# Layer-norm reciprocal deviation moved from GpSimd to ScalarE as Ln and Exp, with a new stage order for the attention and routing pipeline and a paired final sum

A Trainium2 kernel in raw Bass, reviewed for correctness before it was run.

## The reference

~~~python
import numpy as np
import jax
import jax.numpy as jnp
def _softmax(x, axis=-1):
    return jax.nn.softmax(x, axis=axis)
def _gelu(x):
    return jax.nn.gelu(x, approximate=True)
def _silu(x):
    return jax.nn.silu(x)
def _sigmoid(x):
    return jax.nn.sigmoid(x)
def _layernorm(x, axis=-1, eps=1e-05):
    m = jnp.mean(x, axis=axis, keepdims=True)
    v = jnp.var(x, axis=axis, keepdims=True)
    return (x - m) / jnp.sqrt(v + eps)
def _scatter_add(tgt, idx, src, axis=0):
    return tgt.at[idx].add(src)
def _segment_sum(src, seg, n):
    return jax.ops.segment_sum(src, seg, n)
kernel_name = 'mk_seq_preln_d1_jaxref_r8_30cbd6'
def setup_inputs(seed: int=0):
    np.random.seed(seed)
    _w = jnp.asarray
    def _L0_attn_setup():
        import jax, jax.numpy as jnp
        import numpy as np
        DIM = 128
        B, N = (8, 512)
        EPS = 1e-06
        key = jax.random.key(seed)
        k1, k2, k3, k4 = jax.random.split(key, 4)
        x = jax.random.normal(k1, (B, N, DIM), dtype=jnp.float32)
        s = 1.0 / np.sqrt(DIM)
        W_qkv = jax.random.uniform(k2, (3 * DIM, DIM), jnp.float32, -s, s)
        W_out = jax.random.uniform(k3, (DIM, DIM), jnp.float32, -s, s)
        b_out = jax.random.uniform(k4, (DIM,), jnp.float32, -s, s)
        return {'x': x, 'W_qkv': W_qkv, 'W_out': W_out, 'b_out': b_out}
    _L0_attn_in = _L0_attn_setup()
    def _L0_ffn_setup():
        import math
        import jax, jax.numpy as jnp
        from jax import lax
        import numpy as np
        E = 16
        K = 2
        CF = 1.25
        key = jax.random.key(seed)
        k0, k1, k2, k3, k4 = jax.random.split(key, 5)
        B, S, D, H = (2, 256, 128, 128)
        scale = 0.02
        return {'x': jax.random.normal(k0, (B, S, D), dtype=jnp.float32), 'router_w': jax.random.normal(k1, (D, E), dtype=jnp.float32) * scale, 'gate_w': jax.random.normal(k2, (E, D, H), dtype=jnp.float32) * scale, 'up_w': jax.random.normal(k3, (E, D, H), dtype=jnp.float32) * scale, 'down_w': jax.random.normal(k4, (E, H, D), dtype=jnp.float32) * scale}
    _L0_ffn_in = _L0_ffn_setup()
    _d = {'L0_attn_x': _L0_attn_in['x'], 'L0_attn_W_qkv': _L0_attn_in['W_qkv'], 'L0_attn_W_out': _L0_attn_in['W_out'], 'L0_attn_b_out': _L0_attn_in['b_out'], 'L0_ffn_router_w': _L0_ffn_in['router_w'], 'L0_ffn_gate_w': _L0_ffn_in['gate_w'], 'L0_ffn_up_w': _L0_ffn_in['up_w'], 'L0_ffn_down_w': _L0_ffn_in['down_w']}
    _x0 = _d['L0_attn_x']
    _d['L0_attn_x'] = jax.random.normal(jax.random.fold_in(jax.random.key(seed), 1), (16, 256, 128), dtype=_x0.dtype)
    del _x0
    return _d
def reference(L0_attn_x, L0_attn_W_qkv, L0_attn_W_out, L0_attn_b_out, L0_ffn_router_w, L0_ffn_gate_w, L0_ffn_up_w, L0_ffn_down_w):
    def _L0_attn_ref(x, W_qkv, W_out, b_out):
        import jax, jax.numpy as jnp
        import numpy as np
        DIM = 128
        B, N = (8, 512)
        EPS = 1e-06
        qkv = jnp.einsum('bnd,ed->bne', x, W_qkv)
        q, k, v = jnp.split(qkv, 3, axis=-1)
        q = jax.nn.relu(q) + EPS
        k = jax.nn.relu(k) + EPS
        kv = jnp.einsum('bnd,bne->bde', k, v)
        z = 1.0 / (jnp.einsum('bnd,bd->bn', q, k.sum(axis=1)) + EPS)
        attn = jnp.einsum('bnd,bde,bn->bne', q, kv, z)
        return jnp.einsum('bne,fe->bnf', attn, W_out) + b_out
    def _L0_ffn_ref(x, router_w, gate_w, up_w, down_w):
        import math
        import jax, jax.numpy as jnp
        from jax import lax
        import numpy as np
        E = 16
        K = 2
        CF = 1.25
        B, S, D = x.shape
        xf = x.reshape(-1, D)
        T = B * S
        capacity = max(1, math.ceil(T * K / E * CF))
        Cbuf = K * capacity
        logits = xf @ router_w
        probs = jax.nn.softmax(logits, axis=-1)
        w, idx = lax.top_k(probs, K)
        oh = jax.nn.one_hot(idx, E, dtype=w.dtype)
        rank = jnp.cumsum(oh, axis=0) - oh
        myrank = jnp.sum(rank * oh, axis=-1)
        keep = myrank < capacity
        w = jnp.where(keep, w, 0.0)
        flat_e = idx.reshape(-1)
        flat_w = w.reshape(-1)
        keep_f = keep.reshape(-1)
        tok = jnp.repeat(jnp.arange(T, dtype=jnp.int32), K)
        ohk = jax.nn.one_hot(flat_e, E, dtype=jnp.int32) * keep_f[:, None].astype(jnp.int32)
        pos = jnp.cumsum(ohk, axis=0) - ohk
        slot = jnp.sum(pos * ohk, axis=-1)
        e_idx = jnp.where(keep_f, flat_e, E)
        dispatch = jnp.full((E + 1, Cbuf), T, dtype=jnp.int32).at[e_idx, slot].set(tok)
        wbuf = jnp.zeros((E + 1, Cbuf), dtype=w.dtype).at[e_idx, slot].set(flat_w)
        dispatch = dispatch[:E]
        wbuf = wbuf[:E]
        x_pad = jnp.concatenate([xf, jnp.zeros((1, D), xf.dtype)], axis=0)
        xe = x_pad[dispatch]
        gate = jnp.einsum('ecd,edh->ech', xe, gate_w)
        up = jnp.einsum('ecd,edh->ech', xe, up_w)
        hidden = jax.nn.silu(gate) * up
        out = jnp.einsum('ech,ehd->ecd', hidden, down_w)
        out = out * wbuf[:, :, None]
        combined = jnp.zeros((T + 1, D), dtype=xf.dtype).at[dispatch.reshape(-1)].add(out.reshape(-1, D))
        return combined[:T].reshape(B, S, D)
    x = L0_attn_x
    x = x + _L0_attn_ref(_layernorm(x, axis=-1), L0_attn_W_qkv, L0_attn_W_out, L0_attn_b_out)
    x = x + _L0_ffn_ref(_layernorm(x, axis=-1), L0_ffn_router_w, L0_ffn_gate_w, L0_ffn_up_w, L0_ffn_down_w)
    return x
_drawn_inputs = setup_inputs
def setup_inputs(seed=0):
    import zlib
    import numpy as np
    out = dict(_drawn_inputs(seed))
    spreads = {}
    factors = {'L0_ffn_router_w': 8.0, 'L0_ffn_gate_w': 8.0, 'L0_ffn_up_w': 8.0, 'L0_ffn_down_w': 8.0}
    for name, (base, spread) in spreads.items():
        noise = np.random.default_rng([zlib.crc32(name.encode()), seed]).standard_normal(out[name].shape)
        drawn = base * np.exp(spread * noise) if base else spread * noise
        out[name] = jnp.asarray(drawn.astype(out[name].dtype))
    for name, factor in factors.items():
        out[name] = (out[name] * factor).astype(out[name].dtype)
    return out
~~~

## The kernel before

This version passed the check below.

Parts that the change does not touch are left out, as marked.

~~~python
import concourse.bass as bass
from concourse import mybir
from concourse.alu_op_type import AluOpType as ALU
from contextlib import ExitStack
def linear_attention_moe(nc, x, w_qkv, w_out, b_out, router_w, gate_w, up_w, down_w,
                         xbuf, y2, out):
    F32, BF16 = mybir.dt.float32, mybir.dt.bfloat16
    I32, U32 = mybir.dt.int32, mybir.dt.uint32
    ACT = mybir.ActivationFunctionType
    AX = mybir.AxisListType.X
    P = 128
    NB, N, D = x.shape
    TB = N // P
    NT = NB * TB
    E = router_w.shape[1]
    K = 2
    CAP = -(-NB * N * K * 5 // (E * 4))
    BLK = 256
    A = BLK // P
    MAXB = -(-K * CAP // BLK)
    PITCH = MAXB * BLK + BLK
    SPARE = E * PITCH
    U = 4
    MINTURNS = 3
    SPARES = MINTURNS * U - CAP * K // BLK
    DROPPED = SPARE + SPARES * BLK
    MAXN = K * NB * N // BLK + E
    MAXN += -MAXN % U
    NTOK = NB * N
    W = D + 4
    FIRST, TOKEN = D, D + 1
    R = 4
    AHEAD = 3
    ATT_EPS, LN_EPS = 1e-6, 1e-5
    with ExitStack() as ctx:
        def sb(name, shape, dt=F32):
            return ctx.enter_context(nc.sbuf_tensor(name, shape, dt))
        def sem(name):
            return ctx.enter_context(nc.semaphore(name))
        banks = [ctx.enter_context(nc.psum_tensor(f"bank{i}", [P, 512], F32)) for i in range(8)]
# ... lines 41 to 48 left out
        rw_sb = sb("rw_sb", [P, E])
        gu_sb = sb("gu_sb", [P, E + 1, 2 * D])
        dn_sb = sb("dn_sb", [P, E + 1, D])
        ident = sb("ident", [P, P])
        ones_row = sb("ones_row", [1, P])
        ones_col = sb("ones_col", [P, 1])
        ones_bf = sb("ones_bf", [P, P], BF16)
        before = sb("before", [P, P], BF16)
        tri_f = sb("tri_f", [P, P])
        minus_half = sb("minus_half", [P, R, 2, TB])
        eps_col = sb("eps_col", [P, 1])
        tok_i = sb("tok_i", [P, NT], I32)
        tok_f = sb("tok_f", [P, NT])
        blk_i = sb("blk_i", [P, MAXN], I32)
        blk_f = sb("blk_f", [P, MAXN])
        blkrow_f = sb("blkrow_f", [P, MAXN])
        iota_i = sb("iota_i", [P, 3, E], I32)
        iota_e = sb("iota_e", [P, E])
        base_e = sb("base_e", [P, E])
# ... lines 68 to 71 left out
        xs = sb("xs", [P, NT, D])
        xa = sb("xa", [P, NT, D])
        slots = sb("slots", [P, NT * K], U32)
        oh = sb("oh", [P, NT, K, E], BF16)
        kept = sb("kept", [P, NT, K])
        wts = sb("wts", [P, NT, K])
        st1 = sb("st1", [P, R, TB, 6])
        st2 = sb("st2", [P, R, TB, 6])
        mv = sb("mv", [P, R, 2, TB, 2])
        ve = sb("ve", [P, R, 2, TB])
        rs = sb("rs", [P, R, 2, TB])
        nb = sb("nb", [P, R, 2, TB])
        xn = sb("xn", [P, R, TB, D])
        xnT = sb("xnT", [P, R, N])
        qk = sb("qk", [P, R, 2 * N])
        gs = sb("gs", [P, R, 2 * D + 1])
        den = sb("den", [P, R, TB])
        zz = sb("zz", [P, R, TB])
        xf = sb("xf", [P, R, TB, W])
# ... lines 91 to 130 left out
        G = 4
# ... lines 132 to 134 left out
        d_gu, d_dn = sem("d_gu"), sem("d_dn")
        d_x = [sem(f"d_x{i}") for i in range(4)]
        d_zero = sem("d_zero")
        d_spare = sem("d_spare")
        c_tail = sem("c_tail")
        c_pool = sem("c_pool")
        c_dve = sem("c_dve")
        c_w = sem("c_w")
        c_wc = sem("c_wc")
        names = ("st1 ag1 ve rs nb xn T cT QK qr qk G gT M ms O den zz xb x1 st2 ag2 xf T2 cT2 R lmax lsub ex "
                 "mx ix esum rec wraw oh s1 s2 rank rsel p1 pos psel red kept slotk slots tags").split()
        S = {n: sem("a_" + n) for n in names}
        d_sc = [sem(f"d_sc{i}") for i in range(R)]
        t_names = "cnt_ps cnt cnt2 tail more nblk cum skip done blocks eblk skipped skips tables"
        T = {n: sem("t_" + n) for n in t_names.split()}
        d_tail = sem("d_tail")
        d_xe = [sem(f"d_xe{i}") for i in range(U)]
        d_ye = [sem(f"d_ye{i}") for i in range(U)]
        b_names = "guw xeT_ps xeT gu_ps sg hT y_ps ye second dst seen_ye seen_gu".split()
        B = {n: sem("b_" + n) for n in b_names}
# ... lines 155 to 165 left out
        XQ = NT // 4
        def run(steps, order):
            for s in steps:
                for stage, lag in order:
                    if 0 <= s - lag < NB:
                        stage(s - lag)
        STEPS = range(-1, NB + 5)
# ... lines 173 to 179 left out
        def _(sp):
# ... lines 181 to 189 left out
            sp.dma_start(dn_sb[:, 0:E, :], down_w.rearrange("e h d -> h e d")).then_inc(d_dn, 16)
            sp.wait_ge(c_pool, 2)
            sp.wait_ge(c_tail, 2)
            for i in range(SPARES):
# ... lines 194 to 202 left out
            for i in range(4):
                sp.wait_ge(d_sc[i], 4 * NT * K)
            def load(b, u, again):
                if again:
# ... lines 207 to 221 left out
            for g in range(NT // G):
                sp.wait_ge(f_out, G * (g + 1))
                sp.dma_start(out_t[:, G * g:G * g + G, :], xa[:, G * g:G * g + G, :]).then_inc(d_out, 16)
            sp.wait_ge(d_out, 16 * (NT // G))
        @block.gpsimd
        def _(pool):
            nc.gpsimd.memset(zeros[:, :], 0.0).then_inc(c_pool, 1)
            nc.gpsimd.memset(tailrows[:, :, :], 0.0).then_inc(c_pool, 1)
            nc.gpsimd.memset(ident[:, :], 0.0).then_inc(c_pool, 1)
            nc.gpsimd.memset(tri_f[:, :], 1.0).then_inc(c_pool, 1)
            nc.gpsimd.memset(minus_half[:, :, :, :], -0.5).then_inc(c_pool, 1)
            nc.gpsimd.iota(iota_i[:, 0, :], pattern=[[1, E]], base=0, channel_multiplier=0).then_inc(c_pool, 1)
            nc.gpsimd.iota(iota_i[:, 1, :], pattern=[[PITCH, E]], base=0, channel_multiplier=0).then_inc(c_pool, 1)
            nc.gpsimd.iota(tok_i[:, :], pattern=[[P, NT]], base=0, channel_multiplier=1).then_inc(c_pool, 1)
            nc.gpsimd.iota(blk_i[:, :], pattern=[[1, MAXN]], base=0, channel_multiplier=0).then_inc(c_pool, 1)
            nc.gpsimd.iota(steps_i[:, :], pattern=[[BLK, MAXB]], base=0, channel_multiplier=0).then_inc(c_pool, 1)
            pool.wait_ge(c_pool, 10)
            nc.gpsimd.memset(tailrows[:, :, FIRST:FIRST + 1], -1.0).then_inc(c_tail, 1)
            nc.gpsimd.memset(tailrows[:, :, TOKEN:TOKEN + 1], float(K * NTOK)).then_inc(c_tail, 1)
            nc.gpsimd.affine_select(out=ident[:, :], in_=ident[:, :], compare_op=ALU.not_equal, fill=1.0,
                                    base=0, pattern=[[-1, P]], channel_multiplier=1).then_inc(c_pool, 1)
            nc.gpsimd.affine_select(out=tri_f[:, :], in_=tri_f[:, :], compare_op=ALU.is_gt, fill=0.0,
                                    base=0, pattern=[[1, P]], channel_multiplier=-1).then_inc(c_pool, 1)
            def inverse_deviation(g, first, kinds):
                a, b = first % R, g % R + 1
                nc.gpsimd.tensor_scalar(ve[:, a:b, kinds, :], mv[:, a:b, kinds, :, 1], LN_EPS, None, ALU.add).then_inc(S["ve"], 1)
                pool.wait_ge(S["ve"], g + 2)
                nc.gpsimd.tensor_tensor(rs[:, a:b, kinds, :], ve[:, a:b, kinds, :], minus_half[:, a:b, kinds, :],
                                        ALU.pow).then_inc(S["rs"], 1)
            def rs_of(g):
                pool.wait_ge(S["ag2"], g + 1)
                if g + AHEAD < NB:
                    pool.wait_ge(S["ag1"], g + AHEAD + 1)
                inverse_deviation(g, g, slice(0, 2 if g + AHEAD < NB else 1))
            def scatter_rows(c):
                def stage(g):
                    if c == 0:
                        pool.wait_ge(S["slots"], g + 1)
                        pool.wait_ge(S["tags"], g + 1)
                    j = c // K
                    col = (TB * g + j) * K + c % K
                    nc.gpsimd.indirect_dma_start(
                        out=xbuf, out_offset=bass.IndirectOffsetOnAxis(ap=slots[:, col:col + 1], axis=0),
                        in_=xf[:, g % R, j, :], in_offset=None,
                        bounds_check=SPARE - 1, oob_is_err=False).then_inc(d_sc[g % R], 16)
                return stage
            pool.wait_ge(S["ag1"], AHEAD)
            inverse_deviation(-1, -AHEAD, slice(1, 2))
            run(STEPS, [(scatter_rows(0), 4), (scatter_rows(1), 4), (rs_of, 2), (scatter_rows(2), 4), (scatter_rows(3), 4)])
            pool.wait_ge(T["tables"], 1)
            turns = pool.value_load(turns_i[0:1, 0:1], min_val=0, max_val=MAXN // U - MINTURNS) + MINTURNS
            pool.wait_ge(d_zero, 16)
            def scatter(b, u):
                pool.wait_ge(B["dst"], b + 1)
                pool.sem_inc(B["seen_ye"], 1)
                pool.wait_ge(B["ye"], b + 1)
                pool.sem_inc(B["seen_ye"], 1)
                for a in range(A):
# ... lines 280 to 286 left out
            for u in range(U):
                pool.wait_ge(d_ye[u], 16 * A * turns)
                pool.sem_inc(B["seen_ye"], 1)
            pool.sem_inc(y_all, 1)
        @block.scalar
        def _(act):
            act.wait_ge(c_w, 1)
            nc.scalar.activation(wqT[:, :], banks[0][:, 0:D], ACT.Copy)
            nc.scalar.activation(wkT[:, :], banks[0][:, D:2 * D], ACT.Copy)
            nc.scalar.activation(woT[:, :], banks[0][:, 2 * D:3 * D], ACT.Copy)
            nc.scalar.activation(bias_bc[:, :], banks[0][:, 3 * D:4 * D], ACT.Copy).then_inc(c_wc, 1)
            act.wait_ge(c_w, 2)
            nc.scalar.activation(wvo[:, :], banks[2][:, 0:D], ACT.Copy).then_inc(c_wc, 1)
            def cast(name, src, g, out, psum):
                act.wait_ge(S[src], g + 1)
                nc.scalar.activation(out, psum, ACT.Copy).then_inc(S[name], 1)
            def xn_of(q):
                act.wait_ge(S["nb"], 1 if q < AHEAD else q - AHEAD + 2)
                r = (q - AHEAD) % R
                for j in range(TB):
                    ins = nc.scalar.activation(xn[:, q % R, j, :], xs[:, TB * q + j, :], ACT.Identity,
                                               bias=nb[:, r, 1, j:j + 1], scale=rs[:, r, 1, j:j + 1])
                ins.then_inc(S["xn"], 1)
            def xnT_copy(q):
                cast("cT", "T", q, xnT[:, q % R, :], banks[0][:, 0:N])
            def relu(q):
                act.wait_ge(S["QK"], q + 1)
                nc.scalar.activation(qk[:, q % R, :], banks[1][:, :], ACT.Relu).then_inc(S["qr"], 1)
            def relu_eps(q):
                act.wait_ge(S["qr"], q + 1)
                nc.scalar.activation(qk[:, q % R, :], qk[:, q % R, :], ACT.Identity, bias=eps_col[:, :]).then_inc(S["qk"], 1)
            def g_copy(q):
                cast("gT", "G", q, gs[:, q % R, 0:D + 1], banks[2][:, 0:D + 1])
            def m_copy(q):
                cast("ms", "M", q, gs[:, q % R, D + 1:], banks[3][:, 0:D])
            def xf_of(g):
                act.wait_ge(S["nb"], g + 2)
                if g >= R:
                    act.wait_ge(d_sc[g % R], 16 * TB * K * (g // R))
                for j in range(TB):
                    ins = nc.scalar.activation(xf[:, g % R, j, 0:D], xa[:, TB * g + j, :], ACT.Identity,
                                               bias=nb[:, g % R, 0, j:j + 1], scale=rs[:, g % R, 0, j:j + 1])
                ins.then_inc(S["xf"], 1)
            def xfT_copy(g):
                cast("cT2", "T2", g, xfT[:, g % R, :], banks[5][:, 0:N])
            def exponent(g):
                act.wait_ge(S["lsub"], g + 1)
                nc.scalar.activation(ex[:, g % R, :, :], lsub[:, g % R, :, :], ACT.Exp).then_inc(S["ex"], 1)
            def tags(g):
                act.wait_ge(S["ix"], g + 1)
                nc.scalar.activation(xf[:, g % R, :, FIRST], tix[:, g % R, :, 0], ACT.Copy)
                nc.scalar.activation(xf[:, g % R, :, TOKEN], tok_f[:, TB * g:TB * g + TB], ACT.Copy).then_inc(S["tags"], 1)
            act.wait_ge(c_dve, 16)
            run(STEPS, [(relu, 1), (xfT_copy, 3), (relu_eps, 1), (xn_of, 0), (exponent, 3), (g_copy, 1), (xnT_copy, 0),
                        (xf_of, 2), (m_copy, 1), (tags, 3)])
            write_tails(act, 1)
            act.wait_ge(T["tables"], 1)
            turns = act.value_load(turns_i[0:1, 0:1], min_val=0, max_val=MAXN // U - MINTURNS) + MINTURNS
            def xeT_copy(b, u):
                act.wait_ge(B["xeT_ps"], b + 1)
                nc.scalar.activation(xeT[:, u % 2, :], banks[u % 2][:, 0:A * P], ACT.Copy).then_inc(B["xeT"], 1)
            def silu(b, u):
                act.wait_ge(B["gu_ps"], b + 1)
                nc.scalar.activation(sg[:, u % 2, :], banks[2 + u % 2][:, 0:A * P], ACT.Silu).then_inc(B["sg"], 1)
            def y_copy(b, u, turn):
                act.wait_ge(B["y_ps"], b + 1)
                if turn is not None:
                    act.wait_ge(d_ye[u], 16 * A * turn)
                nc.scalar.activation(ye[:, u, :, :], banks[4 + u % 2][:, 0:A * D].rearrange("p (a d) -> p a d", a=A),
                                     ACT.Copy).then_inc(B["ye"], 1)
# ... lines 357 to 364 left out
            y_copy(1, 1, None)
            def turn(i, first):
                for u in range(U):
                    xeT_copy(U * i + u, u)
# ... lines 369 to 372 left out
                turn(i, False)
            silu(U * turns - 1, U - 1)
            y_copy(U * turns - 2, U - 2, turns - 1)
            y_copy(U * turns - 1, U - 1, turns - 1)
            act.wait_ge(y_all, 1)
            for g in range(NT // G):
                act.dma_start(yg[:, 1, G * g:G * g + G, :], y2_t[:, NT + G * g:NT + G * g + G, :]).then_inc(d_yg[g], 16)
        @block.vector
        def _(dve):
            dve.wait_ge(c_pool, 12)
            nc.vector.tensor_copy(before[:, :], tri_f[:, :]).then_inc(c_dve, 1)
            nc.vector.memset(ones_bf[:, :], 1.0).then_inc(c_dve, 1)
            nc.vector.memset(ones_row[:, :], 1.0).then_inc(c_dve, 1)
            nc.vector.memset(ones_col[:, :], 1.0).then_inc(c_dve, 1)
            nc.vector.memset(eps_col[:, :], ATT_EPS).then_inc(c_dve, 1)
            nc.vector.tensor_copy(iota_e[:, :], iota_i[:, 0, :]).then_inc(c_dve, 1)
            nc.vector.tensor_copy(base_e[:, :], iota_i[:, 1, :]).then_inc(c_dve, 1)
            nc.vector.tensor_copy(tok_f[:, :], tok_i[:, :]).then_inc(c_dve, 1)
            nc.vector.tensor_copy(blk_f[:, :], blk_i[:, :]).then_inc(c_dve, 1)
            nc.vector.tensor_scalar(blkrow_f[:, :], blk_i[:, :], float(BLK), None, ALU.mult).then_inc(c_dve, 1)
            nc.vector.memset(xf[:, :, :, W - 2:W], 0.0).then_inc(c_dve, 1)
            nc.vector.tensor_copy(steps_f[:, :], steps_i[:, :]).then_inc(c_dve, 1)
            nc.vector.memset(seen[:, 0, 0, :, :], 0.0).then_inc(c_dve, 1)
            nc.vector.memset(gu_sb[:, E, :], 0.0).then_inc(c_dve, 1)
            nc.vector.memset(dn_sb[:, E, :], 0.0).then_inc(c_dve, 1)
            nc.vector.memset(onesE[:, :], 1.0).then_inc(c_dve, 1)
            dve.wait_ge(c_dve, 16)
            dve.wait_ge(c_wc, 1)
            def stats(st, x_in, q, name):
                for j in range(TB):
                    ins = nc.vector.bn_stats(st[:, q % R, j, :], x_in[:, TB * q + j, :])
                ins.then_inc(S[name], 1)
            def moments(st, q, r, kind, frm, name):
                dve.wait_ge(S[frm], q + 1)
                for j in range(TB):
                    ins = nc.vector.bn_aggr(mv[:, r, kind, j, :], st[:, q % R, j, :])
                ins.then_inc(S[name], 1)
            def st1_of(q):
                if q % (NB // 4) == 0:
                    dve.wait_ge(d_x[q // (NB // 4)], 16)
                stats(st1, xs, q, "st1")
            def ag1_of(q):
                moments(st1, q, (q - AHEAD) % R, 1, "st1", "ag1")
            def offsets(g, first, kinds):
                a, b = first % R, g % R + 1
                dve.wait_ge(S["rs"], g + 2)
                nc.vector.scalar_tensor_tensor(out=nb[:, a:b, kinds, :], in0=mv[:, a:b, kinds, :, 0], scalar=-1.0,
                                               in1=rs[:, a:b, kinds, :], op0=ALU.mult, op1=ALU.mult).then_inc(S["nb"], 1)
            def nb_of(g):
                offsets(g, g, slice(0, 2 if g + AHEAD < NB else 1))
            def add_bias(c):
                dve.wait_ge(d_x[c], 16)
                nc.vector.tensor_tensor(xa[:, c * XQ:(c + 1) * XQ, :], xs[:, c * XQ:(c + 1) * XQ, :],
                                        bias_bc[:, :].unsqueeze(1).to_broadcast([P, XQ, D]), ALU.add).then_inc(S["xb"], 1)
            def attention_sums(q):
                return banks[4][:, 0:TB * (D + 1)].rearrange("p (t d) -> p t d", t=TB)
            def den_of(q):
                dve.wait_ge(S["O"], q + 1)
                nc.vector.tensor_scalar(den[:, q % R, :], attention_sums(q)[:, :, 0], ATT_EPS, None, ALU.add).then_inc(S["den"], 1)
            def zz_of(q):
                dve.wait_ge(S["den"], q + 1)
                nc.vector.reciprocal(zz[:, q % R, :], den[:, q % R, :]).then_inc(S["zz"], 1)
            def x1_of(q):
                dve.wait_ge(S["zz"], q + 1)
                if q % (NB // 4) == 0:
                    dve.wait_ge(S["xb"], q // (NB // 4) + 1)
                for j in range(TB):
                    t = TB * q + j
                    ins = nc.vector.scalar_tensor_tensor(out=xa[:, t, :], in0=attention_sums(q)[:, j, 1:], scalar=zz[:, q % R, j:j + 1],
                                                         in1=xa[:, t, :], op0=ALU.mult, op1=ALU.add)
                ins.then_inc(S["x1"], 1)
            def st2_of(q):
                dve.wait_ge(S["x1"], q + 1)
                stats(st2, xa, q, "st2")
            def ag2_of(q):
                moments(st2, q, q % R, 0, "st2", "ag2")
            def logits():
                return banks[6][:, 0:TB * E].rearrange("p (t e) -> p t e", t=TB)
            def lmax_of(g):
                dve.wait_ge(S["R"], g + 1)
                nc.vector.reduce_max(lmax[:, g % R, :], logits(), AX).then_inc(S["lmax"], 1)
            def lsub_of(g):
                dve.wait_ge(S["lmax"], g + 1)
                nc.vector.tensor_tensor(lsub[:, g % R, :, :], logits(), lmax[:, g % R, :].unsqueeze(2).to_broadcast([P, TB, E]),
                                        ALU.subtract).then_inc(S["lsub"], 1)
            def top_of(g):
                dve.wait_ge(S["ex"], g + 1)
                for j in range(TB):
                    ins = nc.vector.max(top[:, g % R, j, :], ex[:, g % R, j, :])
# ... lines 462 to 467 left out
            def esum_of(g):
                nc.vector.reduce_sum(esum[:, g % R, :], ex[:, g % R, :, :], AX).then_inc(S["esum"], 1)
            def rsum_of(g):
                dve.wait_ge(S["esum"], g + 1)
                nc.vector.reciprocal(rsum[:, g % R, :], esum[:, g % R, :]).then_inc(S["rec"], 1)
            def wraw_of(g):
                dve.wait_ge(S["rec"], g + 1)
                nc.vector.tensor_tensor(wraw[:, g % R, :, :], top[:, g % R, :, 0:K],
                                        rsum[:, g % R, :].unsqueeze(2).to_broadcast([P, TB, K]), ALU.mult).then_inc(S["wraw"], 1)
            def onehot_of(g):
                dve.wait_ge(S["ix"], g + 1)
                nc.vector.tensor_tensor(oh[:, TB * g:TB * g + TB, :, :],
                                        iota_e[:, :].unsqueeze(1).unsqueeze(1).to_broadcast([P, TB, K, E]),
                                        tix[:, g % R, :, 0:K].unsqueeze(3).to_broadcast([P, TB, K, E]),
                                        ALU.is_equal).then_inc(S["oh"], 1)
            def seen_first(g):
                dve.wait_ge(S["oh"], g + 1)
                need(dve, S["s2"], g)
                nc.vector.tensor_tensor(seen[:, g % R, 1, :, :], seen[:, g % R, 0, :, :], oh[:, TB * g, :, :],
                                        ALU.add).then_inc(S["s1"], 1)
            def seen_second(g):
                dve.wait_ge(S["s1"], g + 1)
                nc.vector.tensor_tensor(seen[:, (g + 1) % R, 0, :, :], seen[:, g % R, 1, :, :], oh[:, TB * g + 1, :, :],
                                        ALU.add).then_inc(S["s2"], 1)
            def place(g):
                dve.wait_ge(S["rank"], g + 1)
                rk = banks[7][:, 0:TB * K * E].rearrange("p (t k e) -> p t k e", t=TB, k=K)
                nc.vector.tensor_tensor(sel[:, g % R, 0, :, :, :], rk, oh[:, TB * g:TB * g + TB, :, :], ALU.mult).then_inc(S["rsel"], 1)
                nc.vector.scalar_tensor_tensor(out=p1[:, g % R, :, :], in0=rk[:, :, 1, :], scalar=float(CAP),
                                               in1=base_e[:, :].unsqueeze(1).to_broadcast([P, TB, E]),
                                               op0=ALU.min, op1=ALU.add).then_inc(S["p1"], 1)
                dve.wait_ge(S["p1"], g + 1)
                nc.vector.scalar_tensor_tensor(out=pos[:, g % R, :, :], in0=rk[:, :, 0, :], scalar=float(CAP),
                                               in1=p1[:, g % R, :, :], op0=ALU.min, op1=ALU.add).then_inc(S["pos"], 1)
            def psel_of(g):
                dve.wait_ge(S["pos"], g + 1)
                nc.vector.tensor_tensor(sel[:, g % R, 1, :, :, :], pos[:, g % R, :, :].unsqueeze(2).to_broadcast([P, TB, K, E]),
                                        oh[:, TB * g:TB * g + TB, :, :], ALU.mult).then_inc(S["psel"], 1)
            def red_of(g):
                dve.wait_ge(S["rsel"], g + 1)
                dve.wait_ge(S["psel"], g + 1)
                nc.vector.reduce_sum(rank_slot[:, g % R, :, :, :], sel[:, g % R, :, :, :, :], AX).then_inc(S["red"], 1)
            def kept_of(g):
                dve.wait_ge(S["red"], g + 1)
                nc.vector.tensor_scalar(kept[:, TB * g:TB * g + TB, :], rank_slot[:, g % R, 0, :, :], float(CAP), None,
                                        ALU.is_lt).then_inc(S["kept"], 1)
            def slotk_of(g):
                dve.wait_ge(S["kept"], g + 1)
                nc.vector.scalar_tensor_tensor(out=slotk[:, g % R, :, :], in0=rank_slot[:, g % R, 1, :, :], scalar=float(-DROPPED),
                                               in1=kept[:, TB * g:TB * g + TB, :], op0=ALU.add, op1=ALU.mult).then_inc(S["slotk"], 1)
            def slots_of(g):
                dve.wait_ge(S["slotk"], g + 1)
                nc.vector.tensor_scalar(slots[:, TB * K * g:TB * K * (g + 1)],
                                        slotk[:, g % R, :, :].rearrange("p t k -> p (t k)"), float(DROPPED), None,
                                        ALU.add).then_inc(S["slots"], 1)
            def wts_of(g):
                dve.wait_ge(S["wraw"], g + 1)
                nc.vector.tensor_tensor(wts[:, TB * g:TB * g + TB, :], wraw[:, g % R, :, :], kept[:, TB * g:TB * g + TB, :], ALU.mult)
            for q in range(AHEAD):
                st1_of(q)
            for q in range(AHEAD):
                ag1_of(q)
            offsets(-1, -AHEAD, slice(1, 2))
            dve_order = [(top_of, 3), (index_of, 3), (onehot_of, 3), (seen_first, 3), (esum_of, 3), (nb_of, 2), (place, 3),
                         (psel_of, 3), (lambda q: q >= AHEAD and ag1_of(q), -AHEAD), (red_of, 3), (rsum_of, 3), (kept_of, 3),
                         (wraw_of, 3), (slotk_of, 3), (seen_second, 3), (slots_of, 3), (wts_of, 3),
                         (lambda q: q >= AHEAD and st1_of(q), -AHEAD - 1),
                         (den_of, 1), (zz_of, 1), (x1_of, 1), (lmax_of, 2), (st2_of, 1), (lsub_of, 2), (ag2_of, 1)]
            for s in STEPS:
                if 0 <= s + 1 < 4:
                    add_bias(s + 1)
                run([s], dve_order)
            dve.wait_ge(T["cnt_ps"], 1)
            nc.vector.tensor_scalar(cnt[:, :], banks[7][:, 0:E], float(CAP), None, ALU.min).then_inc(T["cnt"], 1)
            dve.wait_ge(T["cnt"], 1)
            nc.vector.scalar_tensor_tensor(out=cnt2[:, :], in0=banks[7][:, E:2 * E], scalar=float(CAP), in1=cnt[:, :],
                                           op0=ALU.min, op1=ALU.add).then_inc(T["cnt2"], 1)
            dve.wait_ge(T["cnt2"], 1)
            nc.vector.tensor_tensor(tail_i[:, :], cnt2[:, :], base_e[:, :], ALU.add).then_inc(T["tail"], 1)
            nc.vector.tensor_tensor(more[:, :, :], cnt2[:, :].unsqueeze(2).to_broadcast([P, E, MAXB]),
                                    steps_f[:, :].unsqueeze(1).to_broadcast([P, E, MAXB]), ALU.is_gt).then_inc(T["more"], 1)
            dve.wait_ge(T["more"], 1)
            nc.vector.reduce_sum(nblk[:, :], more[:, :, :], AX).then_inc(T["nblk"], 1)
            dve.wait_ge(T["nblk"], 1)
            nc.vector.tensor_tensor_scan(cum[:, :], onesE[:, :], nblk[:, :], 0.0, ALU.mult, ALU.add).then_inc(T["cum"], 1)
            dve.wait_ge(T["cum"], 1)
            nc.vector.tensor_tensor(done[:, :, :], cum[:, :].unsqueeze(1).to_broadcast([P, MAXN, E]),
                                    blk_f[:, :].unsqueeze(2).to_broadcast([P, MAXN, E]), ALU.is_le).then_inc(T["done"], 1)
            nc.vector.tensor_scalar(skip[:, :], nblk[:, :], float(-BLK), float(PITCH), ALU.mult, ALU.add).then_inc(T["skip"], 1)
            nc.vector.tensor_scalar(blocks[:, :], cum[:, E - 1:E], float(MINTURNS * U), None, ALU.max).then_inc(T["blocks"], 1)
            dve.wait_ge(T["done"], 1)
            nc.vector.reduce_sum(eblk[:, :], done[:, :, :], AX).then_inc(T["eblk"], 1)
# ... lines 560 to 568 left out
            dve.wait_ge(T["skips"], 1)
            nc.vector.tensor_tensor(row_i[:, :], skips[:, :], blkrow_f[:, :], ALU.add).then_inc(T["tables"], 1)
            dve.wait_ge(T["tables"], 1)
            turns = dve.value_load(turns_i[0:1, 0:1], min_val=0, max_val=MAXN // U - MINTURNS) + MINTURNS
# ... lines 573 to 579 left out
            def targets(b, u, turn):
# ... lines 581 to 589 left out
                nc.vector.scalar_tensor_tensor(out=dst[:, u, :], in0=second[:, u, :], scalar=float(NTOK), in1=xe[:, u, :, TOKEN],
                                               op0=ALU.mult, op1=ALU.add).then_inc(B["dst"], 1)
            def hidden(b, u):
                dve.wait_ge(B["sg"], b + 1)
# ... lines 594 to 598 left out
                targets(u, u, 1)
                if u:
                    hidden(u - 1, u - 1)
            with dve.Fori(1, turns) as i:
                for u in range(U):
                    weights(U * i + u, u, True)
                    targets(U * i + u, u, i + 1)
                    hidden(U * i + u - 1, (u - 1) % U)
            hidden(U * turns - 1, U - 1)
            for j in range(NT):
                if j % G == 0:
                    dve.wait_ge(d_yg[j // G], 16 * K)
                nc.vector.scalar_tensor_tensor(out=ysum[:, j % 4, :], in0=yg[:, 0, j, :], scalar=wts[:, j, 0:1],
                                               in1=xa[:, j, :], op0=ALU.mult, op1=ALU.add).then_inc(f_sum, 1)
                dve.wait_ge(f_sum, j + 1)
                nc.vector.scalar_tensor_tensor(out=xa[:, j, :], in0=yg[:, 1, j, :], scalar=wts[:, j, 1:2],
                                               in1=ysum[:, j % 4, :], op0=ALU.mult, op1=ALU.add).then_inc(f_out, 1)
        @block.tensor
        def _(pe):
            mm = nc.tensor.matmul
            pe.wait_ge(c_pool, 11)
            pe.wait_ge(c_dve, 3)
            pe.wait_ge(d_w, 64)
            nc.tensor.transpose(banks[0][:, 0:D], wqkv_sb[:, 0, :], ident[:, :])
            nc.tensor.transpose(banks[0][:, D:2 * D], wqkv_sb[:, 1, :], ident[:, :])
            nc.tensor.transpose(banks[0][:, 2 * D:3 * D], wout_sb[:, :], ident[:, :])
            mm(banks[0][:, 3 * D:4 * D], ones_row[:, :], brow[:, :], start=True, stop=True).then_inc(c_w, 1)
            pe.wait_ge(c_wc, 1)
            mm(banks[2][:, 0:D], wqkv_sb[:, 2, :], woT[:, :], start=True, stop=True).then_inc(c_w, 1)
            pe.wait_ge(c_dve, 16)
            pe.wait_ge(c_wc, 2)
            def rank_of(g):
                pe.wait_ge(S["s1"], g + 1)
                need(pe, S["rsel"], g)
                need(pe, S["pos"], g)
                r = banks[7][:, 0:TB * K * E]
                mm(r, before[:, :], oh[:, TB * g:TB * g + TB, :, :].rearrange("p t k e -> p (t k e)"), start=True, stop=False)
                mm(r, ones_bf[:, :], seen[:, g % R, :, :, :].rearrange("p t k e -> p (t k e)"), start=False, stop=True).then_inc(S["rank"], 1)
            def transposes(bank, src, name):
# ... lines 638 to 640 left out
            def xn_transposed(q):
                pe.wait_ge(S["xn"], q + 1)
                need(pe, S["cT"], q)
                transposes(0, lambda j: xn[:, q % R, j, :], "T")
            def qk_of(q):
                pe.wait_ge(S["cT"], q + 1)
                need(pe, S["qr"], q)
                for j in range(TB):
                    mm(banks[1][:, N + j * D:N + (j + 1) * D], xnT[:, q % R, j * P:(j + 1) * P], wkT[:, :], start=True, stop=True)
                mm(banks[1][:, 0:N], wqT[:, :], xnT[:, q % R, :], start=True, stop=True).then_inc(S["QK"], 1)
            def g_of(q):
                pe.wait_ge(S["qk"], q + 1)
                need(pe, S["gT"], q)
                k = qk[:, q % R, N:].rearrange("p (t d) -> p t d", t=TB)
# ... lines 655 to 659 left out
            def m_of(q):
                pe.wait_ge(S["gT"], q + 1)
                need(pe, S["ms"], q)
                mm(banks[3][:, 0:D], gs[:, q % R, 0:D], wvo[:, :], start=True, stop=True).then_inc(S["M"], 1)
            def o_of(q):
                pe.wait_ge(S["ms"], q + 1)
                need(pe, S["x1"], q)
                for j in range(TB):
# ... lines 668 to 670 left out
            def xf_transposed(g):
                pe.wait_ge(S["xf"], g + 1)
                need(pe, S["cT2"], g)
                transposes(5, lambda j: xf[:, g % R, j, 0:D], "T2")
            def logits_of(g):
                pe.wait_ge(S["cT2"], g + 1)
                need(pe, S["lsub"], g)
                for j in range(TB):
                    ins = mm(banks[6][:, j * E:(j + 1) * E], xfT[:, g % R, j * P:(j + 1) * P], rw_sb[:, :], start=True, stop=True)
                ins.then_inc(S["R"], 1)
            run(STEPS, [(rank_of, 3), (qk_of, 0), (xf_transposed, 2), (o_of, 1), (logits_of, 2), (g_of, 0),
                        (xn_transposed, -1), (m_of, 0)])
            pe.wait_ge(S["slots"], NB)
            pe.wait_ge(S["s2"], NB)
            mm(banks[7][:, 0:K * E], ones_bf[:, :], seen[:, NB % R, 0, :, :].rearrange("p k e -> p (k e)"),
               start=True, stop=True).then_inc(T["cnt_ps"], 1)
# ... lines 687 to 732 left out
_INS = ['L0_attn_x', 'L0_attn_W_qkv', 'L0_attn_W_out', 'L0_attn_b_out', 'L0_ffn_router_w',
        'L0_ffn_gate_w', 'L0_ffn_up_w', 'L0_ffn_down_w']
def kernel(**inputs):
# ... lines 736 to 741 left out
    for name in _INS:
        a = _np.ascontiguousarray(inputs[name])
        arrays[f"in_{name}_dram"] = a
        args.append(nc.dram_tensor(f"in_{name}_dram", a.shape, _mybir.dt.from_np(a.dtype), kind="ExternalInput").ap())
    f32 = _mybir.dt.float32
    D = inputs['L0_attn_x'].shape[-1]
    E, CAPK, BLK = inputs['L0_ffn_router_w'].shape[1], 1280, 256
    T = inputs['L0_attn_x'].shape[0] * inputs['L0_attn_x'].shape[1]
    rows = E * (CAPK + BLK) + 7 * BLK
    xbuf = nc.dram_tensor("expert_rows", (rows, D + 4), f32).ap()
    y2 = nc.dram_tensor("expert_results", (2 * T, D), f32).ap()
    out = nc.dram_tensor("out_0_dram", tuple(inputs['L0_attn_x'].shape), f32, kind="ExternalOutput").ap()
# ... lines 754 to 757 left out
~~~

## The change

The change takes the reciprocal square root of both layer norms off GpSimd, where it was an add followed by a pow. It computes it on ScalarE as exp(-0.5 * ln(var + eps)), so GpSimd only scatters rows in the first phase. The ScalarE and VectorE stage lists are reordered with shorter lags, so that each result is consumed about a step sooner and dependent VectorE stages have independent work between them. The last weighted sum handles tiles in pairs, so the second operation of one tile does not wait directly behind the first.

~~~diff
--- before.py
+++ after.py
@@ -54,9 +54,9 @@
         ones_col = sb("ones_col", [P, 1])
         ones_bf = sb("ones_bf", [P, P], BF16)
         before = sb("before", [P, P], BF16)
         tri_f = sb("tri_f", [P, P])
-        minus_half = sb("minus_half", [P, R, 2, TB])
+        ln_eps = sb("ln_eps", [P, 1])
         eps_col = sb("eps_col", [P, 1])
         tok_i = sb("tok_i", [P, NT], I32)
         tok_f = sb("tok_f", [P, NT])
         blk_i = sb("blk_i", [P, MAXN], I32)
@@ -77,9 +77,9 @@
         wts = sb("wts", [P, NT, K])
         st1 = sb("st1", [P, R, TB, 6])
         st2 = sb("st2", [P, R, TB, 6])
         mv = sb("mv", [P, R, 2, TB, 2])
-        ve = sb("ve", [P, R, 2, TB])
+        lv = sb("lv", [P, R, 2, TB])
         rs = sb("rs", [P, R, 2, TB])
         nb = sb("nb", [P, R, 2, TB])
         xn = sb("xn", [P, R, TB, D])
         xnT = sb("xnT", [P, R, N])
@@ -140,9 +140,9 @@
         c_pool = sem("c_pool")
         c_dve = sem("c_dve")
         c_w = sem("c_w")
         c_wc = sem("c_wc")
-        names = ("st1 ag1 ve rs nb xn T cT QK qr qk G gT M ms O den zz xb x1 st2 ag2 xf T2 cT2 R lmax lsub ex "
+        names = ("st1 ag1 lv rs nb xn T cT QK qr qk G gT M ms O den zz xb x1 st2 ag2 xf T2 cT2 R lmax lsub ex "
                  "mx ix esum rec wraw oh s1 s2 rank rsel p1 pos psel red kept slotk slots tags").split()
         S = {n: sem("a_" + n) for n in names}
         d_sc = [sem(f"d_sc{i}") for i in range(R)]
         t_names = "cnt_ps cnt cnt2 tail more nblk cum skip done blocks eblk skipped skips tables"
@@ -228,32 +228,20 @@
             nc.gpsimd.memset(zeros[:, :], 0.0).then_inc(c_pool, 1)
             nc.gpsimd.memset(tailrows[:, :, :], 0.0).then_inc(c_pool, 1)
             nc.gpsimd.memset(ident[:, :], 0.0).then_inc(c_pool, 1)
             nc.gpsimd.memset(tri_f[:, :], 1.0).then_inc(c_pool, 1)
-            nc.gpsimd.memset(minus_half[:, :, :, :], -0.5).then_inc(c_pool, 1)
             nc.gpsimd.iota(iota_i[:, 0, :], pattern=[[1, E]], base=0, channel_multiplier=0).then_inc(c_pool, 1)
             nc.gpsimd.iota(iota_i[:, 1, :], pattern=[[PITCH, E]], base=0, channel_multiplier=0).then_inc(c_pool, 1)
             nc.gpsimd.iota(tok_i[:, :], pattern=[[P, NT]], base=0, channel_multiplier=1).then_inc(c_pool, 1)
             nc.gpsimd.iota(blk_i[:, :], pattern=[[1, MAXN]], base=0, channel_multiplier=0).then_inc(c_pool, 1)
             nc.gpsimd.iota(steps_i[:, :], pattern=[[BLK, MAXB]], base=0, channel_multiplier=0).then_inc(c_pool, 1)
-            pool.wait_ge(c_pool, 10)
+            pool.wait_ge(c_pool, 9)
             nc.gpsimd.memset(tailrows[:, :, FIRST:FIRST + 1], -1.0).then_inc(c_tail, 1)
             nc.gpsimd.memset(tailrows[:, :, TOKEN:TOKEN + 1], float(K * NTOK)).then_inc(c_tail, 1)
             nc.gpsimd.affine_select(out=ident[:, :], in_=ident[:, :], compare_op=ALU.not_equal, fill=1.0,
                                     base=0, pattern=[[-1, P]], channel_multiplier=1).then_inc(c_pool, 1)
             nc.gpsimd.affine_select(out=tri_f[:, :], in_=tri_f[:, :], compare_op=ALU.is_gt, fill=0.0,
                                     base=0, pattern=[[1, P]], channel_multiplier=-1).then_inc(c_pool, 1)
-            def inverse_deviation(g, first, kinds):
-                a, b = first % R, g % R + 1
-                nc.gpsimd.tensor_scalar(ve[:, a:b, kinds, :], mv[:, a:b, kinds, :, 1], LN_EPS, None, ALU.add).then_inc(S["ve"], 1)
-                pool.wait_ge(S["ve"], g + 2)
-                nc.gpsimd.tensor_tensor(rs[:, a:b, kinds, :], ve[:, a:b, kinds, :], minus_half[:, a:b, kinds, :],
-                                        ALU.pow).then_inc(S["rs"], 1)
-            def rs_of(g):
-                pool.wait_ge(S["ag2"], g + 1)
-                if g + AHEAD < NB:
-                    pool.wait_ge(S["ag1"], g + AHEAD + 1)
-                inverse_deviation(g, g, slice(0, 2 if g + AHEAD < NB else 1))
             def scatter_rows(c):
                 def stage(g):
                     if c == 0:
                         pool.wait_ge(S["slots"], g + 1)
@@ -264,11 +252,9 @@
                         out=xbuf, out_offset=bass.IndirectOffsetOnAxis(ap=slots[:, col:col + 1], axis=0),
                         in_=xf[:, g % R, j, :], in_offset=None,
                         bounds_check=SPARE - 1, oob_is_err=False).then_inc(d_sc[g % R], 16)
                 return stage
-            pool.wait_ge(S["ag1"], AHEAD)
-            inverse_deviation(-1, -AHEAD, slice(1, 2))
-            run(STEPS, [(scatter_rows(0), 4), (scatter_rows(1), 4), (rs_of, 2), (scatter_rows(2), 4), (scatter_rows(3), 4)])
+            run(STEPS, [(scatter_rows(c), 3) for c in range(TB * K)])
             pool.wait_ge(T["tables"], 1)
             turns = pool.value_load(turns_i[0:1, 0:1], min_val=0, max_val=MAXN // U - MINTURNS) + MINTURNS
             pool.wait_ge(d_zero, 16)
             def scatter(b, u):
@@ -314,8 +300,22 @@
                 nc.scalar.activation(qk[:, q % R, :], banks[1][:, :], ACT.Relu).then_inc(S["qr"], 1)
             def relu_eps(q):
                 act.wait_ge(S["qr"], q + 1)
                 nc.scalar.activation(qk[:, q % R, :], qk[:, q % R, :], ACT.Identity, bias=eps_col[:, :]).then_inc(S["qk"], 1)
+            def log_var(g, first, kinds):
+                a, b = first % R, g % R + 1
+                nc.scalar.activation(lv[:, a:b, kinds, :], mv[:, a:b, kinds, :, 1], ACT.Ln, bias=ln_eps[:, :]).then_inc(S["lv"], 1)
+            def inverse_deviation(g, first, kinds):
+                a, b = first % R, g % R + 1
+                act.wait_ge(S["lv"], g + 2)
+                nc.scalar.activation(rs[:, a:b, kinds, :], lv[:, a:b, kinds, :], ACT.Exp, scale=-0.5).then_inc(S["rs"], 1)
+            def lv_of(g):
+                act.wait_ge(S["ag2"], g + 1)
+                if g + AHEAD < NB:
+                    act.wait_ge(S["ag1"], g + AHEAD + 1)
+                log_var(g, g, slice(0, 2 if g + AHEAD < NB else 1))
+            def rs_of(g):
+                inverse_deviation(g, g, slice(0, 2 if g + AHEAD < NB else 1))
             def g_copy(q):
                 cast("gT", "G", q, gs[:, q % R, 0:D + 1], banks[2][:, 0:D + 1])
             def m_copy(q):
                 cast("ms", "M", q, gs[:, q % R, D + 1:], banks[3][:, 0:D])
@@ -335,11 +335,14 @@
             def tags(g):
                 act.wait_ge(S["ix"], g + 1)
                 nc.scalar.activation(xf[:, g % R, :, FIRST], tix[:, g % R, :, 0], ACT.Copy)
                 nc.scalar.activation(xf[:, g % R, :, TOKEN], tok_f[:, TB * g:TB * g + TB], ACT.Copy).then_inc(S["tags"], 1)
-            act.wait_ge(c_dve, 16)
-            run(STEPS, [(relu, 1), (xfT_copy, 3), (relu_eps, 1), (xn_of, 0), (exponent, 3), (g_copy, 1), (xnT_copy, 0),
-                        (xf_of, 2), (m_copy, 1), (tags, 3)])
+            act.wait_ge(c_dve, 17)
+            act.wait_ge(S["ag1"], AHEAD)
+            log_var(-1, -AHEAD, slice(1, 2))
+            inverse_deviation(-1, -AHEAD, slice(1, 2))
+            run(STEPS, [(exponent, 3), (rs_of, 2), (g_copy, 1), (xnT_copy, 0), (xf_of, 2), (m_copy, 1), (relu, 0), (xfT_copy, 2),
+                        (relu_eps, 0), (tags, 3), (xn_of, -1), (lv_of, 1)])
             write_tails(act, 1)
             act.wait_ge(T["tables"], 1)
             turns = act.value_load(turns_i[0:1, 0:1], min_val=0, max_val=MAXN // U - MINTURNS) + MINTURNS
             def xeT_copy(b, u):
@@ -378,14 +381,15 @@
             for g in range(NT // G):
                 act.dma_start(yg[:, 1, G * g:G * g + G, :], y2_t[:, NT + G * g:NT + G * g + G, :]).then_inc(d_yg[g], 16)
         @block.vector
         def _(dve):
-            dve.wait_ge(c_pool, 12)
+            dve.wait_ge(c_pool, 11)
             nc.vector.tensor_copy(before[:, :], tri_f[:, :]).then_inc(c_dve, 1)
             nc.vector.memset(ones_bf[:, :], 1.0).then_inc(c_dve, 1)
             nc.vector.memset(ones_row[:, :], 1.0).then_inc(c_dve, 1)
             nc.vector.memset(ones_col[:, :], 1.0).then_inc(c_dve, 1)
             nc.vector.memset(eps_col[:, :], ATT_EPS).then_inc(c_dve, 1)
+            nc.vector.memset(ln_eps[:, :], LN_EPS).then_inc(c_dve, 1)
             nc.vector.tensor_copy(iota_e[:, :], iota_i[:, 0, :]).then_inc(c_dve, 1)
             nc.vector.tensor_copy(base_e[:, :], iota_i[:, 1, :]).then_inc(c_dve, 1)
             nc.vector.tensor_copy(tok_f[:, :], tok_i[:, :]).then_inc(c_dve, 1)
             nc.vector.tensor_copy(blk_f[:, :], blk_i[:, :]).then_inc(c_dve, 1)
@@ -395,9 +399,9 @@
             nc.vector.memset(seen[:, 0, 0, :, :], 0.0).then_inc(c_dve, 1)
             nc.vector.memset(gu_sb[:, E, :], 0.0).then_inc(c_dve, 1)
             nc.vector.memset(dn_sb[:, E, :], 0.0).then_inc(c_dve, 1)
             nc.vector.memset(onesE[:, :], 1.0).then_inc(c_dve, 1)
-            dve.wait_ge(c_dve, 16)
+            dve.wait_ge(c_dve, 17)
             dve.wait_ge(c_wc, 1)
             def stats(st, x_in, q, name):
                 for j in range(TB):
                     ins = nc.vector.bn_stats(st[:, q % R, j, :], x_in[:, TB * q + j, :])
@@ -527,13 +531,13 @@
                 st1_of(q)
             for q in range(AHEAD):
                 ag1_of(q)
             offsets(-1, -AHEAD, slice(1, 2))
-            dve_order = [(top_of, 3), (index_of, 3), (onehot_of, 3), (seen_first, 3), (esum_of, 3), (nb_of, 2), (place, 3),
-                         (psel_of, 3), (lambda q: q >= AHEAD and ag1_of(q), -AHEAD), (red_of, 3), (rsum_of, 3), (kept_of, 3),
-                         (wraw_of, 3), (slotk_of, 3), (seen_second, 3), (slots_of, 3), (wts_of, 3),
-                         (lambda q: q >= AHEAD and st1_of(q), -AHEAD - 1),
-                         (den_of, 1), (zz_of, 1), (x1_of, 1), (lmax_of, 2), (st2_of, 1), (lsub_of, 2), (ag2_of, 1)]
+            dve_order = [(esum_of, 3), (lambda q: q >= AHEAD and ag1_of(q), 1 - AHEAD), (place, 3), (rsum_of, 3), (psel_of, 3),
+                         (wraw_of, 3), (red_of, 3), (seen_second, 3), (kept_of, 3), (den_of, 1), (slotk_of, 3), (zz_of, 1),
+                         (slots_of, 3), (x1_of, 1), (wts_of, 3), (st2_of, 1), (lmax_of, 2), (ag2_of, 1), (lsub_of, 2),
+                         (lambda q: q >= AHEAD and st1_of(q), -AHEAD), (top_of, 2), (nb_of, 1), (index_of, 2),
+                         (onehot_of, 2), (seen_first, 2)]
             for s in STEPS:
                 if 0 <= s + 1 < 4:
                     add_bias(s + 1)
                 run([s], dve_order)
@@ -604,29 +608,35 @@
                     weights(U * i + u, u, True)
                     targets(U * i + u, u, i + 1)
                     hidden(U * i + u - 1, (u - 1) % U)
             hidden(U * turns - 1, U - 1)
-            for j in range(NT):
+            def first_choice(j):
                 if j % G == 0:
                     dve.wait_ge(d_yg[j // G], 16 * K)
                 nc.vector.scalar_tensor_tensor(out=ysum[:, j % 4, :], in0=yg[:, 0, j, :], scalar=wts[:, j, 0:1],
                                                in1=xa[:, j, :], op0=ALU.mult, op1=ALU.add).then_inc(f_sum, 1)
+            def second_choice(j):
                 dve.wait_ge(f_sum, j + 1)
                 nc.vector.scalar_tensor_tensor(out=xa[:, j, :], in0=yg[:, 1, j, :], scalar=wts[:, j, 1:2],
                                                in1=ysum[:, j % 4, :], op0=ALU.mult, op1=ALU.add).then_inc(f_out, 1)
+            for j in range(0, NT, 2):
+                first_choice(j)
+                first_choice(j + 1)
+                second_choice(j)
+                second_choice(j + 1)
         @block.tensor
         def _(pe):
             mm = nc.tensor.matmul
-            pe.wait_ge(c_pool, 11)
+            pe.wait_ge(c_pool, 10)
             pe.wait_ge(c_dve, 3)
             pe.wait_ge(d_w, 64)
             nc.tensor.transpose(banks[0][:, 0:D], wqkv_sb[:, 0, :], ident[:, :])
             nc.tensor.transpose(banks[0][:, D:2 * D], wqkv_sb[:, 1, :], ident[:, :])
             nc.tensor.transpose(banks[0][:, 2 * D:3 * D], wout_sb[:, :], ident[:, :])
             mm(banks[0][:, 3 * D:4 * D], ones_row[:, :], brow[:, :], start=True, stop=True).then_inc(c_w, 1)
             pe.wait_ge(c_wc, 1)
             mm(banks[2][:, 0:D], wqkv_sb[:, 2, :], woT[:, :], start=True, stop=True).then_inc(c_w, 1)
-            pe.wait_ge(c_dve, 16)
+            pe.wait_ge(c_dve, 17)
             pe.wait_ge(c_wc, 2)
             def rank_of(g):
                 pe.wait_ge(S["s1"], g + 1)
                 need(pe, S["rsel"], g)
~~~

## The check

The check is the build for the chip, then a run in the instruction-level simulator with its race detector on. The run must end, and the outputs must be finite and agree with the reference within bounds. The ways it can end:

A. it passes
B. a data race: two accesses to the same memory (SBUF, PSUM or DRAM) that nothing orders, a PSUM bank conflict among them
C. a semaphore race: a wait that different increments can meet, or an increment or clear that is not ordered with a wait and can change what the wait sees
D. deadlock or hang: instructions wait on each other for ever, whether the build finds the cycle, the simulator stops, or the run times out
E. NaN or inf turns up in an output or on the way
F. wrong values: finite, but they differ from the reference by more than the check allows
G. a read of memory that was never written or still holds another tile's data, or an access out of bounds
H. the build refuses the kernel: no space, an operand or instruction that the hardware rules do not allow, or a check of the builder such as low-precision accumulation
I. the chip stops the program with an error

## The review, before the run

Sizes: NB=16, TB=2, NT=32, R=4, AHEAD=3. Steps run from -1 to 20.

**Setup counts.** Pool loses one memset, so nine increments precede `pool.wait_ge(c_pool, 9)`. The `ident` select makes 10, which PE waits for, and `tri_f` makes 11, which VectorE waits for. VectorE gains `ln_eps`, which gives 17 increments of `c_dve`. ACT, PE and VectorE all wait for 17. `ones_row` is still the third increment, so PE's wait for 3 holds.

**Deadlock, the place that deserves the least trust.** At step s the orders are:
- ACT: exponent(s-3), rs(s-2), g_copy(s-1), xnT_copy(s), xf(s-2), m_copy(s-1), relu(s), xfT_copy(s-2), relu_eps(s), tags(s-3), xn(s+1), lv(s-1).
- VectorE ends with lsub(s-2), st1(s+3), top(s-2), nb(s-1), index, onehot, seen_first(s-2).

VectorE's top(s-2) and nb(s-1) wait for the first two ACT stages of step s+1. Those need lsub(s-2), issued before top, and lv(s-1). lv(s-1) needs ag2(s-1) and ag1(s+2), both earlier in VectorE's step s.

VectorE's lmax(s-2) needs PE logits(s-2), which needs xfT_copy(s-2) in ACT step s, ahead of lv. relu(s) needs qk(s), which needs xnT_copy(s), earlier on ACT. PE's rank(s-3) needs seen_first(s-3) from VectorE step s-1. PE's m(s) needs g_copy(s) in ACT step s+1, which waits for g(s) and stands behind exponent(s-2) and rs(s-1). No cycle appears.

Start: ag1(0..2), then log_var(-1), rs, offsets(-1), xn(0). End: nb(15) at VectorE step 16 meets rs(15) at ACT step 17.

**Semaphores of the new chain.** `S["lv"]` and `S["rs"]` reach 1 from the prologue and g+2 from group g, which matches `act.wait_ge(S["lv"], g + 2)` and the wait in `offsets`. ScalarE is the only engine that increments either.

**Ring reuse.**
- `mv` kind 1: ag1(q) at step q-2 overwrites what lv(q-7) read. nb(q-7) at step q-6 had already waited for rs(q-7).
- `mv` kind 0: ag2(q) at step q+1 follows nb(q-4) at step q-3.
- `rs`: rs(g) overwrites what nb(g-4) read. xf(g-4) on ACT waited for that nb. The other readers, xf(g-4) and xn(g-1), are earlier on ACT itself, and rs(g) waits there for the `lv` increment of group g, which ACT issues after both.
- `nb`: nb(g) waits for rs(g), which ACT issues after xf(g-4) and xn(g-1).
- `lv` is private to ScalarE, and its write-then-read is guarded.
- `xf`: `act.wait_ge(d_sc[g % R], 16 * TB * K * (g // R))` counts 64 per group. Scatters wait for slots and tags, and tags(g) follows xf(g) on ACT.
- `qk`: relu(q) waits for QK(q), which PE issues after its last reads of group q-4.
- `tix`: index(g) follows top(g), which waits for ex(g), issued on ACT after tags(g-4).
- `seen`: seen_second(g) overwrites what rank(g-3) read, and place(g-3) waited for it.

**Same-engine reads on VectorE.** esum has no wait, but top(g) waited for ex one step earlier. seen_first(s-2) waits for s2 from seen_second(s-3), earlier in the step. wts follows slotk, which waited for kept.

**PSUM.** In the attention and routing pipeline, banks 0 to 7 keep one writer and one reading engine each. The `need` calls and reader waits are unchanged.

**Uninitialised reads.** The prologue touches slots 1 to 3, kind 1 only, which are exactly the outputs of ag1(0..2). Group g=0 reads slot 0, filled by ag2(0) and ag1(3). For g of 13 and above only kind 0 is touched.

**Final sum.** `ysum` has four slots. first_choice(j+4) comes after second_choice(j+2) has waited for an increment issued after second_choice(j). `f_out` still rises in tile order.

**Legality and numerics.** The new activations have at most three free dimensions, and the bias is a [P,1] operand. var + 1e-5 is positive. The Trainium skill's ScalarE page lists Ln and Exp as ordinary functions, with table loads placed by the back end. A small error in the second norm's `rs` scales all logits of a token alike. An error in the first norm only perturbs the attention term, so a routing flip is unlikely.

Chances: A 88%, B 3%, C 1%, D 3%, E 1%, F 2%, G 0.5%, H 1%, I 0.5%.

Forecast: A

## The result

The version passed the check.

## Which parts matter

Each of these was run through the same check:

- the change without its part at lines 382 to 399 (from `dve.wait_ge(c_pool, 12)`) of the kernel before: deadlocked ("DeadlockException: Deadlock detected! / simulate(): machine quiescent with 22 timeline(s) still parked — deadlock: /   core 0 I-1435: parked on SemWait { wait: SyncWait { sync_type: semaphore, id: 110, ant_name: Some("c_pool"), wait_mode: sem_ge_imm, wait_value: Some(12), wait_reg: None }, receive_overhead_ns: 7 }")

## Why

The recorded result is a pass, and one partial revert decides one place: the setup counts.

**Setup counts.** Pool now has four memsets and five iotas before `pool.wait_ge(c_pool, 9)`, then two `affine_select`s. That makes 11 increments of `c_pool` in all. VectorE's first line is `dve.wait_ge(c_pool, 11)`. In the run without the part at lines 382 to 399, VectorE kept waiting for 12. The tool reported a deadlock with a wait on `c_pool` for 12. The waiter stands first in VectorE's code, Pool's last increment is the `tri_f` select, and no twelfth increment exists.

That run also lacked the `ln_eps` memset. `act.wait_ge(c_dve, 17)` could then have met only 16 increments, and `ln_eps` would have gone unwritten. The reported wait hides both.

**Stage order.** At step s ScalarE runs `(exponent, 3), (rs_of, 2)` first and `(relu, 0)` later. The head position of `exponent` matters:
- relu(s) waits for `QK`.
- On PE, qk(s) stands behind rank(s-3), by `(rank_of, 3), (qk_of, 0)`.
- rank(s-3) waits for `s1` from seen_first(s-3), near the end of VectorE's step s-1.
- In that step seen_first(s-3) stands behind top(s-3), which waits for ex(s-3).

ScalarE issues ex(s-3) in step s, before relu(s), so the chain ends. With `exponent` after `relu`, as the old list had it, the new lags would close the circle (not run).

**The norm chain.** lv(s-1) is last on ScalarE. It needs ag2(s-1), hence x1(s-1), O(s-1) and the copy m_copy(s-1), which precedes it in the step. rs(s-1) is the second stage of the next step, behind `exponent`, and VectorE's nb(s-1) waits for it. xf(s-1) on ScalarE comes after that rs. Putting `lv_of` before `m_copy`, or `rs_of` after `xf_of`, would deadlock (not run).

**Counts of the chain.** The prologue gives `lv` and `rs` one increment each, and group g brings them to g + 2. That is what `act.wait_ge(S["lv"], g + 2)` and the wait in `offsets` ask for.

**Reuse.** `mv`, `lv`, `rs` and `nb` have four slots. nb(g) waits for rs(g), which ScalarE issues after xf(g-4) and xn(g-1), the last readers of the old `nb` slot. ag1(q) rewrites a slot last used by group q-7, and VectorE waited for rs(q-7) four steps earlier. `seen_first` now shares a step with the previous group's `seen_second`. It stands last in `dve_order`, so its wait on `s2` can be met.

**Final sum.** Pairs use two of the four `ysum` slots. first_choice(j + 4) follows second_choice(j + 2), whose wait on `f_sum` needs an increment issued after second_choice(j). G is 4, so only an even j takes the wait on `d_yg`, and j + 1 lies in the same group.

**Numbers.** The bias keeps the argument of `ACT.Ln` at about 1e-5 or more, so exp(-0.5·ln) is finite.

The evidence does not settle how much margin the values have. No stage was moved or `need` call removed on its own, so the ordering arguments rest on reading the code and on the clean run. The body of `need` is among the lines left out.

## On a chip

The Trainium skill's page "ScalarE: Activation LUTs" gives Exp a 400 ULP generation budget and says that a function missing from the active table set does not fault but writes a wrong result, so the new Ln and Exp pair rests on the table loads and on the real tables' error. Whether that error could change a top-2 choice or a capacity cut on a chip is shown by nothing here.

## The review in hindsight

The forecast was right. The decisive steps were the counts, "nine increments precede `pool.wait_ge(c_pool, 9)`" with 11 for VectorE and 17 for `c_dve`, and the trace of the new lags across engines. The partial revert confirmed the count on `c_pool`: a wait for 12 cannot be met.

One leg of the deadlock trace was left short. The review closed relu(s) with "relu(s) needs qk(s), which needs xnT_copy(s), earlier on ACT". It listed rank(s-3) separately and did not join the two. qk(s) stands behind rank(s-3) on PE, so relu(s) also depends on exponent(s-3) through VectorE. The order `(exponent, 3)` before `(relu, 0)` closes that leg. The conclusion holds, but this tight dependency should have been written out. The PSUM paragraph relied on unchanged waits without tracing each bank under the new lags.

## What to carry to other kernels

When a setup instruction that increments a shared counter is removed or added, recount every wait on that counter on every engine; in the partial revert here, a wait left at 12 against 11 increments stopped the run. When stages are reordered with new lags, follow each wait to its producer and also past every stage that stands ahead of the producer on its engine. When a function moves to ScalarE's tables, the skill's warning on missing functions remains to be checked on a chip.
